# A change to a kernel

A Trainium2 kernel in raw Bass. Each change is traced through the code before it is run; then its result is given, and at the end why.

## The inputs

The reference program's inputs, by name, type and shape:

~~~text
x: float32 [32, 128, 128]
ctx_1024: float32 [32, 128, 128]
mask_BxS2_bf1: bool [32, 128]
mask_BxS_ik0: int32 [32, 128]
L0_xattn_Wq: float32 [128, 128]
L0_xattn_bq: float32 [128]
L0_xattn_Wk: float32 [128, 128]
L0_xattn_bk: float32 [128]
L0_xattn_Wv: float32 [128, 128]
L0_xattn_bv: float32 [128]
L0_xattn_Wo: float32 [128, 128]
L0_xattn_bo: float32 [128]
L0_ffn_w_gate: float32 [128, 8]
L0_ffn_w1: float32 [8, 128, 512]
L0_ffn_w2: float32 [8, 512, 128]
L1_xattn_Wq: float32 [128, 1024]
L1_xattn_Wkv: float32 [128, 2048]
L1_xattn_Wout: float32 [1024, 128]
L1_xattn_bout: float32 [128]
L1_ffn_w1: float32 [128, 512]
L1_ffn_b1: float32 [512]
L1_ffn_w2: float32 [512, 128]
L1_ffn_b2: float32 [128]
~~~

## The kernel

This version passes the check below. Parts that the changes do not touch are left out, as marked.

~~~python
import concourse.bass as bass
from concourse import mybir
from contextlib import ExitStack
FP32 = mybir.dt.float32
FP32R = mybir.dt.float32r
BF16 = mybir.dt.bfloat16
U8 = mybir.dt.uint8
U32 = mybir.dt.uint32
I32 = mybir.dt.int32
ALU = mybir.AluOpType
ACT = mybir.ActivationFunctionType
AXX = mybir.AxisListType.X
NB = 32
P = 128
NH = 16
G = 4
NU = NH // G
DH0 = P // NH
DH1 = 64
INNER = NH * DH1
PAIRS = INNER // P
NE = 8
HC = 4
REPS = 4
TILE = 2 * P
REGION = NB * P + TILE
MAX_TILES = 2 * NB * P // TILE + NE
EPS = 1e-5
FILL0 = 1e8
FILL1 = 1e6
def bf16_parts(value):
    import numpy as np
    parts, rest = [], np.float32(value)
    for _ in range(3):
        bits = np.array([rest], np.float32).view(np.uint32)
        part = ((bits + 0x7FFF + ((bits >> 16) & 1)) & 0xFFFF0000).astype(np.uint32).view(np.float32)[0]
        parts.append(float(part))
        rest = np.float32(rest - part)
    return parts
def over_steps(engine, step, first, last, ahead, behind=2):
    loop_start = (behind + 1) // 2
    loop_end = (NB - 1 - ahead) // 2
    for n in range(first, 2 * loop_start):
        step(n, n % 2)
    with engine.Fori(loop_start, loop_end) as i:
        step(i * 2, 0)
        step(i * 2 + 1, 1)
    for n in range(2 * loop_end, last + 1):
        step(n, n % 2)
def exists(m):
    return not isinstance(m, int) or 0 <= m < NB
def loads(m, p):
    return 8 * (m - p) + 16
def is_first(n):
    return isinstance(n, int) and n == -1
def wait(engine, semaphore, value):
    if isinstance(value, int) and value <= 0:
        return
    engine.wait_ge(semaphore, value)
def build(nc, x, ctx_in, mask_keys, mask_queries, wq0, bq0, wk0, bk0, wv0, bv0, wo0, bo0,
          gate_w, moe_w1, moe_w2, wq1, wkv1, wout1, bout1, ffn_w1, ffn_b1, ffn_w2, ffn_b2, out, c_dram, xs, ys):
    ctx = ExitStack()
    with ctx:
        def sb(name, shape, dt=FP32):
            return ctx.enter_context(nc.sbuf_tensor(name, shape, dt))
        def sem(name):
            return ctx.enter_context(nc.semaphore(name))
        ctx.enter_context(nc.allow_non_contiguous_dma(reason="small bias and weight layouts"))
        bank = [ctx.enter_context(nc.psum_tensor(f"bank{i}", [P, 512], FP32)) for i in range(8)]
        S_BANK, T_BANK = bank[0:2], bank[2:4]
        Y_BANK = (bank[4], bank[5], bank[6], bank[4])
# ... lines 72 to 82 left out
        zero = sb("zero", [P, P])
        X = sb("X", [P, NB, P])
# ... lines 85 to 91 left out
        brow_f = sb("brow_f", [1, 5, 3, P])
        brow_b = sb("brow_b", [1, 4, 3, P], BF16)
        brow = sb("brow", [P, 4, P], BF16)
        mk_bc = sb("mk_bc", [P, NB * P], U8)
        mk3 = sb("mk3", [3, NB * P], U8)
        mk_rows = sb("mk_rows", [P, NB * P], BF16)
# ... lines 98 to 101 left out
        YT = sb("YT", [P, 2, NH, P])
        VZ = YT
        KT1, QT1 = YT[:, :, 0:PAIRS, :], YT[:, :, PAIRS:, :]
        wqk1 = sb("wqk1", [P, 2, INNER])
        wv1 = sb("wv1", [P, INNER])
        wout = sb("wout", [P, PAIRS, P])
        gw = sb("gw", [P, NE])
        w1 = sb("w1", [P, NE, HC * P])
        w2 = sb("w2", [P, NE, HC, P])
        f1 = sb("f1", [P, HC * P])
        f2 = sb("f2", [P, HC, P])
        fb1 = sb("fb1", [P, HC])
# ... lines 114 to 117 left out
        XN = sb("XN", [P, 2, P])
        CX = sb("CX", [P, 2, P])
        XCT = sb("XCT", [P, 2, 2, P])
        QF = sb("QF", [P, 2, NU, P])
        HF = sb("HF", [P, 2, NU, P])
        QS = sb("QS", [P, 2, NU, P], FP32R)
        QC, KC, PARTS = QF[:, 0, 0, :], QF[:, 1, 0, :], HF[:, 0, :, :]
        KBD = sb("KBD", [P, 2, NU, G, P], FP32R)
        wide = sb("wide", [P, 2 * 2 * PAIRS, P])
        XK = wide[:, 0:2, :]
        V1 = wide[:, 0:2 * PAIRS, :].rearrange("p (a k) s -> p a (k s)", a=2).rearrange("p a (h d) -> p a h d", h=NH)
        OT = wide[:, 2 * PAIRS:, :].rearrange("p (a k) s -> p a k s", a=2)
        OT0 = sb("OT0", [P, 2, P])
        RB = sb("RB", [P, P])
# ... lines 132 to 134 left out
        PR = sb("PR", [P, NU, G * P])
        PT = sb("PT", [P, 2, G * P])
        PTC = w1[:, 0:NU, :]
        XND = sb("XND", [P, P])
        XDT = sb("XDT", [P, P])
        H = sb("H", [P, 2, HC, P])
# ... lines 141 to 161 left out
        slot = sb("slot", [P, 2, NB], U32)
        XL, XT, YB = (PR[:, k, 0:TILE].rearrange("p (h s) -> p h s", h=2) for k in range(3))
        gidx = sb("gidx", [P, 2, 2], U32)
        GY = QF[:, 0, :, :].rearrange("p (a i) s -> p a i s", a=2)
        acc = QF[:, 1, 0:2, :]
        ld_bias, ld_mask, ld_w0, ld_w1, ld_ffn = (sem(s) for s in ("ld_bias", "ld_mask", "ld_w0", "ld_w1", "ld_ffn"))
        ld_bqk, ld_gate, ld_x0, ld_x1, ld_x, ld_w2, ld_mq = (
            sem(s) for s in ("ld_bqk", "ld_gate", "ld_x0", "ld_x1", "ld_x", "ld_w2", "ld_mq"))
        const_ready, pool_self, dve_self = (sem(s) for s in ("const_ready", "pool_self", "dve_self"))
        set_pe, set_copy, rows_moved, bd_zeroed = (sem(s) for s in ("set_pe", "set_copy", "rows_moved", "bd_zeroed"))
        rows_zeroed = sem("rows_zeroed")
        c_ready, c_stored = (sem(s) for s in ("c_ready", "c_stored"))
        wq_scaled = sem("wq_scaled")
        parts_ready, out_stored = sem("parts_ready"), [sem("out_stored0"), sem("out_stored1")]
        def wait_apart(engine, *counts):
            counts = [(s, v if isinstance(v, int) else engine.to_reg(v)) for s, v in counts]
            engine.wait_ge(const_ready, 1)
            for s, v in counts:
                wait(engine, s, v)
        def names(prefix, words):
            return {w: sem(f"{prefix}_{w}") for w in words.split()}
# ... lines 183 to 185 left out
        rt = names("rt", "stat var veps rstd xn kept tr xct lg lgc top8 topi tope hot chosen cnt place next picked slots "
                         "placed sc0 sc1 zeroed counts tiles final gap egap")
# ... lines 188 to 191 left out
        x_v = x.rearrange("b s d -> s b d")
        flat_mask = mask_keys.rearrange("b s -> (b s)")
        def norm_dve_stats(dve, s, prev_x, m, p):
            if prev_x is not None:
                wait(dve, prev_x, m + 1)
            nc.vector.bn_stats(stats[:, p, :], X[:, m, :]).then_inc(s["stat"], 1)
            wait_apart(dve, (s["stat"], m + 1), (s["rstd"], m - 1))
            nc.vector.bn_aggr(mv[:, p, :], stats[:, p, :]).then_inc(s["var"], 1)
        def norm_pool(pool, s, m, p):
            p = 2 if s is d or s is rt else p
            wait_apart(pool, (s["var"], m + 1))
            nc.gpsimd.tensor_scalar(veps[:, p, :], mv[:, p, 1:2], EPS, None, ALU.add).then_inc(s["veps"], 1)
            wait(pool, s["veps"], m + 1)
            wait(pool, s["xn"], m if s is d or s is rt else m - 1)
            nc.gpsimd.tensor_tensor(rstd[:, p, :], veps[:, p, :], expo[:], ALU.pow).then_inc(s["rstd"], 1)
        def norm_dve_apply(dve, s, m, p):
            wait(dve, s["rstd"], m + 1)
            wait(dve, s["tr"], m - 1)
            nc.vector.tensor_scalar(XN[:, p, :], X[:, m, :], mv[:, p, 0:1], rstd[:, p, :],
                                    ALU.subtract, ALU.mult).then_inc(s["xn"], 1)
        def norm_alone_stats(dve, s, prev, m):
            wait_apart(dve, (prev, m + 1))
            nc.vector.bn_stats(stats[:, 2, :], X[:, bass.ds(m, 1), :].rearrange("p o d -> p (o d)")).then_inc(s["stat"], 1)
            wait_apart(dve, (s["stat"], m + 1), (s["rstd"], m))
            nc.vector.bn_aggr(mv[:, 2, :], stats[:, 2, :]).then_inc(s["var"], 1)
        def norm_alone_apply(dve, s, m):
            wait(dve, s["rstd"], m + 1)
            wait(dve, s["tr"], m)
            if s is rt:
                wait(dve, s["kept"], m)
            nc.vector.tensor_scalar(XND[:], X[:, bass.ds(m, 1), :].rearrange("p o d -> p (o d)"), mv[:, 2, 0:1],
                                    rstd[:, 2, :], ALU.subtract, ALU.mult).then_inc(s["xn"], 1)
        def load_ctx(sp, s, m, p):
            wait(sp, s["tr"], m - 1)
            sp.dma_start(CX[:, p, :], ctx_in[m]).then_inc(s[f"ctx{p}"], 16)
        def zero_last_tile(engine, e):
            fill = engine.value_load(fill_row[0:1, e:e + 1], min_val=e * REGION, max_val=e * REGION + NB * P)
            engine.dma_start(xs[bass.ds(fill, TILE), :].rearrange("(k p) d -> p k d", p=P),
                             zero[:].unsqueeze(1).broadcast_to([P, 2, P])).then_inc(rt["zeroed"], 16)
        def scale_pool(pool, s, m, p, g):
            wait(pool, s["rd"], NU * m + g + 1)
            unit = PR[:, g, :].rearrange("p (j k) -> p j k", j=G)
            nc.gpsimd.tensor_tensor(unit, unit, rden[:, p, G * g:G * g + G].unsqueeze(2).broadcast_to([P, G, P]),
                                    ALU.mult).then_inc(s["nm"], 1)
        def diagonal(p):
            first = VZ[:, p, :, 0:DH0]
            (row, (step, count), inner) = first.ap
            return bass.AP(first.tensor, first.offset, [row, [step + DH0, count], inner])
        def spread(m_parity, operand):
            base = 2 * 4 * P * m_parity + 4 * P * operand
            return ys[base:base + 4 * P, :]
        def slots(n, p):
            q = 1 - p
            return [((n, p, k), (n - 1, q, k + 2) if k < 2 else (n, p, k - 2), (n - 1, q, k + 1) if k < 3 else (n, p, 0))
                    for k in range(NU)]
        @block.sync
        def _(sp):
            for src, i in ((wq0, 0), (wk0, 1)):
                sp.dma_start(nat0[:, i, :], src).then_inc(ld_w0, 16)
            sp.dma_start(X[:, 0:2, :], x_v[:, 0:2, :]).then_inc(ld_x0, 16)
            def early_loads(n):
                if n == -3:
                    for i, src in enumerate((bq0, bk0)):
                        sp.dma_start(bqk[:, i:i + 1], src.unsqueeze(1)).then_inc(ld_bqk, 16)
                    sp.dma_start(mk_bc[:, 0:4 * P], flat_mask[0:4 * P].partition_broadcast(P)).then_inc(ld_mask, 16)
                    sp.dma_start(mk3[:], flat_mask.partition_broadcast(3)).then_inc(ld_mask, 16)
                    for src, i in ((wv0, 2), (wo0, 3)):
                        sp.dma_start(nat0[:, i, :], src).then_inc(ld_w2, 16)
                    sp.dma_start(gw[:], gate_w).then_inc(ld_gate, 16)
                if n == -2:
                    sp.wait_ge(const_ready, 1)
                    sp.wait_ge(rows_zeroed, 1)
                    sp.wait_ge(parts_ready, 1)
                    for r in range(3):
                        sp.dma_start(brow[r:r + 1, :, :], brow_b[0:1, :, r, :]).then_inc(rows_moved, 16)
                if n == -1:
                    sp.dma_start(X[:, 8:20, :], x_v[:, 8:20, :]).then_inc(ld_x, 16)
                    sp.dma_start(mk_bc[:, 4 * P:], flat_mask[4 * P:].partition_broadcast(P)).then_inc(ld_x, 16)
                if n == 0:
                    sp.dma_start(X[:, 20:, :], x_v[:, 20:, :]).then_inc(ld_x, 16)
                    sp.dma_start(mq_i[:], mask_queries).then_inc(ld_mq, 16)
                if n == 1:
                    sp.dma_start(w1[:], moe_w1.rearrange("e d h -> d e h")).then_inc(ld_ffn, 16)
                if n == 2:
                    sp.dma_start(w2[:], moe_w2.rearrange("e (c p) d -> p e c d", p=P)).then_inc(ld_ffn, 16)
                if n == 3:
                    for t, src in ((wqk1[:, 0, :], wq1), (wqk1[:, 1, :], wkv1[:, 0:INNER]), (wv1[:], wkv1[:, INNER:]),
                                   (wout[:], wout1.rearrange("(c p) d -> p c d", p=P))):
                        sp.dma_start(t, src).then_inc(ld_w1, 16)
                    sp.dma_start(f1[:], ffn_w1).then_inc(ld_ffn, 16)
                    sp.dma_start(f2[:], ffn_w2.rearrange("(c p) d -> p c d", p=P)).then_inc(ld_ffn, 16)
                    sp.dma_start(fb1[:], ffn_b1.rearrange("(c p) -> p c", p=P)).then_inc(ld_ffn, 16)
                    sp.dma_start(ys[2 * NB * P:, :].rearrange("(k p) d -> p k d", p=P),
                                 zero[:].unsqueeze(1).broadcast_to([P, 2 * NE, P])).then_inc(rt["zeroed"], 16)
            def step0(n, p):
                if exists(n + 1):
                    m = n + 1
                    if isinstance(n, int) and m < 2:
                        sp.wait_ge(bd_zeroed, m + 1)
                    wait_apart(sp, (a["kw"], 16 * (m + 1)), (a["s"], NU * (m - 1)))
                    for j in range(G):
                        rows = spread(1 - p, 1).rearrange("(g j x) s -> j x g s", g=NU, j=G)[j]
                        sp.dma_start(KBD[32 * j:32 * j + 32, 1 - p, :, j, :].bitcast(FP32), rows).then_inc(a["bd"], 16)
                    wait_apart(sp, (a["qw"], 32 * (m + 1)))
                    sp.dma_start(QS[:, 1 - p, :, :].bitcast(FP32),
                                 spread(1 - p, 0).rearrange("(g x) s -> x g s", g=NU)).then_inc(a["qs"], 16)
                if exists(n + 3):
                    load_ctx(sp, a, n + 3, 1 - p)
                if isinstance(n, int):
                    early_loads(n)
                if exists(n + 2):
                    m = n + 2
                    wait_apart(sp, (a["kl"], m + 1), (a["bd"], 16 * G * (m - 1)))
                    sp.dma_start(spread(p, 1).rearrange("(c o i) s -> c o i s", o=2, i=2),
                                 PARTS[:, 0:2, :].unsqueeze(1).broadcast_to([P, 2, 2, P])).then_inc(a["kw"], 16)
                    wait_apart(sp, (a["ql"], m + 1), (a["qs"], 16 * (m - 1)))
                    for o in range(2):
                        sp.dma_start(spread(p, 0).rearrange("(c o i) s -> o c i s", o=2, i=2)[o],
                                     PARTS[:, 2 + o, :].unsqueeze(1).broadcast_to([P, 2, P])).then_inc(a["qw"], 16)
            over_steps(sp, step0, -3, NB, 3, 4)
            sp.wait_ge(c_ready, 1)
            sp.dma_start(c_dram, mq_b[:]).then_inc(c_stored, 16)
            sp.wait_ge(c_stored, 16)
            sp.wait_ge(rows_zeroed, 5)
            sp.wait_ge(rows_zeroed, 3)
            sp.wait_ge(rt["counts"], 1)
            for e in range(NE // 2):
# ... lines 319 to 322 left out
            sp.wait_ge(rt["sc1"], NB * 16)
            sp.wait_ge(rt["zeroed"], (NE + 1) * 16)
            for e in range(NE):
                shift = sp.value_load(row_shift[0:1, e:e + 1], min_val=0, max_val=e * REGION)
# ... lines 327 to 334 left out
            def step1(n, p):
                if exists(n + 2):
                    load_ctx(sp, c, n + 2, p)
                if exists(n + 1):
                    wait(sp, c["s"], NU * n)
                    for half in range(2):
                        sp.dma_start(c_rows[DH1 * half:DH1 * half + 3, 1 - p, :], c_dram[n + 1]).then_inc(c[f"mask{1 - p}"], 16)
                if exists(n - 2):
                    wait(sp, d["x"], n - 1)
                    sp.dma_start(out[n - 2], acc[:, p, :]).then_inc(out_stored[p], 16)
# ... lines 345 to 348 left out
        def _(pool):
            nc.gpsimd.memset(ident[:], 0.0).then_inc(pool_self, 1)
            nc.gpsimd.memset(patt[0:1, 3:], 0.0)
            for k in range(3):
# ... lines 353 to 355 left out
            pool.wait_ge(pool_self, 1)
            nc.gpsimd.affine_select(out=ident[:], in_=ident[:], compare_op=ALU.not_equal, fill=1.0, base=0,
                                    pattern=[[-1, P]], channel_multiplier=1).then_inc(const_ready, 1)
            nc.gpsimd.memset(ones3[:], 1.0)
            nc.gpsimd.memset(brow[:], 0.0).then_inc(rows_zeroed, 1)
            flat_kbd = KBD[:].rearrange("p a g j s -> p a (g j s)").bitcast(FP32)
            nc.gpsimd.memset(mk_rows[:].bitcast(FP32), 0.0).then_inc(rows_zeroed, 1)
            nc.gpsimd.memset(flat_kbd[:, 0, :], 0.0).then_inc(bd_zeroed, 1)
            nc.gpsimd.memset(flat_kbd[:, 1, :], 0.0).then_inc(bd_zeroed, 1)
            def late_constants(n):
                if n == -2:
                    nc.gpsimd.memset(zero[:], 0.0).then_inc(rows_zeroed, 1)
                    nc.gpsimd.iota(iota_e[:], [[1, NE]], base=0, channel_multiplier=0, allow_small_or_imprecise_dtypes=True)
                    nc.gpsimd.iota(iota_t[:], [[TILE, NB - 1]], base=TILE, channel_multiplier=0, allow_small_or_imprecise_dtypes=True)
                    nc.gpsimd.memset(onesb[:], 1.0)
                    nc.gpsimd.memset(upper[:], 1.0).then_inc(pool_self, 1)
                    nc.gpsimd.iota(next_row[:], [[REGION, NE]], base=0, channel_multiplier=0, allow_small_or_imprecise_dtypes=True)
                    nc.gpsimd.iota(region[:], [[REGION, NE]], base=0, channel_multiplier=0, allow_small_or_imprecise_dtypes=True)
                    pool.wait_ge(pool_self, 2)
                    nc.gpsimd.affine_select(out=upper[:], in_=upper[:], compare_op=ALU.is_gt, fill=0.0, base=0,
                                            pattern=[[1, P]], channel_multiplier=-1).then_inc(rows_zeroed, 1)
                if n == 1:
                    nc.gpsimd.memset(ones_row[:], 1.0)
                    nc.gpsimd.memset(c_rows[:], 0.0).then_inc(rows_zeroed, 1)
            def step0(n, p):
                if exists(n - 1):
                    wait_apart(pool, (a["rd"], n), (a["rt"], n - 1))
                    nc.gpsimd.tensor_copy(RB[:].rearrange("p (h d) -> p h d", h=NH),
                                          rden[:, 1 - p, :].unsqueeze(2).broadcast_to([P, NH, DH0])).then_inc(a["rb"], 1)
                if exists(n - 2):
                    norm_pool(pool, rt, n - 2, p)
                if exists(n + 3):
                    norm_pool(pool, a, n + 3, 1 - p)
                if isinstance(n, int):
                    late_constants(n)
                for k in (1, 2):
                    if exists(n - 4):
                        wait_apart(pool, (rt["placed"], n - 3), (rt["kept"], n - 3))
                        nc.gpsimd.indirect_dma_start(xs, bass.IndirectOffsetOnAxis(scat_idx[:, p, k - 1:k], 0), XK[:, p, :],
                                                     None).then_inc(rt[f"sc{p}"], 16)
                if exists(n - 2):
                    wait_apart(pool, (rt["xn"], n - 1), *([(rt[f"sc{p}"], 2 * loads(n - 4, p))] if exists(n - 4) else []))
                    nc.gpsimd.tensor_copy(XK[:, p, :], XND[:]).then_inc(rt["kept"], 1)
# ... lines 399 to 428 left out
        def _(act):
# ... lines 430 to 432 left out
            def read_xct(s, m, p, both, free_sem, free_count):
                M_BANK = M2_BANK if s is a else bank[7]
                act.wait_ge(s["tr"], m + 1)
                wait(act, free_sem, free_count)
                k = 2 if both else 1
                nc.scalar.activation(XCT[:, p, 0:k, :], M_BANK[:, 0:k * P].rearrange("p (k s) -> p k s", k=k),
                                     ACT.Copy).then_inc(s["xct"], 1)
            def exponentials(s, m, p, g):
                wait_apart(act, (s["mx"], NU * m + g + 1), (s["t"], NU * (m - 1) + g + 1))
                for j in range(G):
                    h = G * g + j
                    last = nc.scalar.activation(PR[:, g, j * P:(j + 1) * P], S_BANK[g % 2][:, j * P:(j + 1) * P], ACT.Exp,
                                                bias=nmx[:, p, h:h + 1], accum_out=den[:, p, h:h + 1])
                last.then_inc(s["e"], 1)
            def read_PT(s, m, g):
                act.wait_ge(s["t"], NU * m + g + 1)
                wait(act, s["pv"], NU * (m - 1) + g + 1 if s is c else NU * m + g - 1)
                nc.scalar.activation(PTC[:, g, :] if s is c else PT[:, g % 2, :], T_BANK[g % 2][:], ACT.Copy).then_inc(s["pt1"], 1)
            def step0(n, p):
                q, m, l = 1 - p, n + 1, n + 2
                if exists(l):
                    read_xct(a, l, p, True, a["v0"], l - 1)
                if exists(n):
                    exponentials(a, n, p, 0)
                if exists(l):
                    act.wait_ge(a["qc"], l + 1)
                    wait(act, a["qw"], 32 * l)
                    nc.scalar.activation(PARTS[:, 2, :].bitcast(FP32R), QC, ACT.Copy).then_inc(a["qh"], 1)
                if exists(n - 1):
                    read_PT(a, n - 1, 3)
                if exists(n):
                    exponentials(a, n, p, 1)
                if exists(n - 1):
                    act.wait_ge(a["pv"], NU * n)
                    wait(act, a["o"], n - 2)
                    nc.scalar.activation(OT0[:, q, :], bank[6][:, 0:P], ACT.Copy).then_inc(a["oT"], 1)
                if exists(n):
                    exponentials(a, n, p, 2)
                if exists(n):
                    read_PT(a, n, 1)
                    exponentials(a, n, p, 3)
                if exists(m):
                    act.wait_ge(a["v0"], m + 1)
                    wait(act, a["pv"], NU * (m - 1))
                    nc.scalar.activation(diagonal(q), bank[4][:, 2 * P:3 * P].rearrange("p (h d) -> p h d", h=NH),
                                         ACT.Copy).then_inc(a["vc"], 1)
# ... lines 479 to 496 left out
                def read_v(half):
                    act.wait_ge(c["v"], 2 * m + half + 1)
                    wait(act, c["pv"], NU * (m - 1))
                    nc.scalar.activation(V1[:, q, 8 * half:8 * half + 8, :], bank[5 + half][:].rearrange("p (h d) -> p h d", h=8),
                                         ACT.Copy).then_inc(c["vc"], 1)
                def read_heads(half):
                    act.wait_ge(c["pv"], NU * (n - 1) + 2 * half + 2)
                    wait(act, c["o"], n - 2)
                    nc.scalar.activation(OT[:, q, 4 * half:4 * half + 4, :].rearrange("p c s -> p (c s)"), bank[5 + half][:],
                                         ACT.Copy).then_inc(c["oT"], 1)
# ... lines 507 to 528 left out
        def _(dve):
            chain = [0]
            def link(ins):
                chain[0] += 1
                ins.then_inc(dve_self, 1)
                dve.wait_ge(dve_self, chain[0])
            link(nc.vector.memset(VZ[:], 0.0))
            def weights_and_masks(n):
                if n == -3:
                    dve.wait_ge(ld_bias, 64)
                    link(nc.vector.tensor_copy(brow_b[:, :, 0, :], brow_f[:, 0:4, 0, :]))
                    link(nc.vector.tensor_tensor(brow_f[:, 0:4, 1, :], brow_f[:, 0:4, 0, :], brow_b[:, :, 0, :], ALU.subtract))
                    link(nc.vector.tensor_copy(brow_b[:, :, 1, :], brow_f[:, 0:4, 1, :]))
                    nc.vector.tensor_tensor(brow_b[:, :, 2, :], brow_f[:, 0:4, 1, :], brow_b[:, :, 1, :],
                                            ALU.subtract).then_inc(parts_ready, 1)
                    dve.wait_ge(ld_x0, 16)
                if n == -2:
                    dve.wait_ge(set_pe, 1)
                    nc.vector.tensor_copy(wqkT[:].rearrange("p i c -> p (i c)"), bank[1][:, 0:2 * P]).then_inc(set_copy, 1)
                    dve.wait_ge(ld_bqk, 32)
                    dve.wait_ge(ld_mask, 32)
                    link(nc.vector.tensor_scalar(bqk[:, 0:1], bqk[:, 0:1], float(DH0) ** -0.5, None, ALU.mult))
                if n == -1:
                    dve.wait_ge(set_pe, 2)
                    nc.vector.tensor_copy(wv0T[:], bank[2][:, 0:P])
                    nc.vector.tensor_copy(wo0T[:], bank[2][:, P:2 * P])
                    link(nc.vector.tensor_copy(pcol[:], bank[2][:, 2 * P:2 * P + 1]))
                    dve.wait_ge(rows_zeroed, 2)
                    nc.vector.tensor_scalar(mk_rows[0:3, 0:4 * P], mk3[:, 0:4 * P], -1.0, pcol[0:3, 0:1],
                                            ALU.add, ALU.mult).then_inc(set_copy, 1)
                    dve.wait_ge(ld_x1, 16)
                if n == 1:
                    nc.vector.tensor_scalar(mk_rows[0:3, 4 * P:], mk3[:, 4 * P:], -1.0, pcol[0:3, 0:1],
                                            ALU.add, ALU.mult).then_inc(set_copy, 1)
                if n == 2:
                    dve.wait_ge(ld_x, 48)
                    dve.wait_ge(rows_zeroed, 4)
                if n == 3:
                    dve.wait_ge(ld_mq, 16)
                    link(nc.vector.tensor_scalar(mq_f[:, 0, :], mq_i[:], -1.0, 1.0, ALU.mult, ALU.add))
                    link(nc.vector.tensor_scalar(mq_f[:, 1, :], mq_f[:, 0, :], -FILL1, None, ALU.mult))
                    link(nc.vector.tensor_copy(mq_b[:, 0, :], mq_f[:, 1, :]))
                    link(nc.vector.tensor_tensor(mq_f[:, 2, :], mq_f[:, 1, :], mq_b[:, 0, :], ALU.subtract))
                    link(nc.vector.tensor_copy(mq_b[:, 1, :], mq_f[:, 2, :]))
                    nc.vector.tensor_tensor(mq_b[:, 2, :], mq_f[:, 2, :], mq_b[:, 1, :], ALU.subtract).then_inc(c_ready, 1)
            def row_max(s, m, p, g):
                dve.wait_ge(s["s"], NU * m + g + 1)
                nc.vector.tensor_reduce(nmx[:, p, G * g:G * g + G], S_BANK[g % 2][:].rearrange("p (j k) -> p j k", j=G),
                                        AXX, ALU.max, negate=True).then_inc(s["mx"], 1)
            def sums_reciprocal(s, m, p, g):
                dve.wait_ge(s["e"], NU * m + g + 1)
                nc.vector.reciprocal(rden[:, p, G * g:G * g + G], den[:, p, G * g:G * g + G]).then_inc(s["rd"], 1)
            def read_PT(s, m, g):
                dve.wait_ge(s["t"], NU * m + g + 1)
                wait(dve, s["pv"], NU * (m - 1) + g + 1 if s is c else NU * m + g - 1)
                nc.vector.tensor_copy(PTC[:, g, :] if s is c else PT[:, g % 2, :], T_BANK[g % 2][:]).then_inc(s["pt0"], 1)
            def step0(n, p):
                q, l = 1 - p, n + 2
# ... lines 587 to 600 left out
                    nc.vector.tensor_tensor(picked[:], hot1[:], place[:].unsqueeze(1).broadcast_to([P, 2, NE]),
                                            ALU.mult).then_inc(rt["picked"], 1)
                if exists(n - 2):
                    norm_alone_stats(dve, rt, a["x"], n - 2)
                if exists(n + 3):
                    norm_dve_stats(dve, a, None, n + 3, q)
                if exists(l):
                    dve.wait_ge(a["kq"], l + 1)
                    nc.vector.scalar_tensor_tensor(KC, bank[4][:, 0:P], bqk[:, 1:2], mk_bc[:, bass.ds(l * P, P)],
                                                   ALU.add, ALU.mult).then_inc(a["kc"], 1)
                    wait(dve, a["qh"], l)
                    nc.vector.tensor_scalar(QC, bank[4][:, P:2 * P], float(DH0) ** -0.5, bqk[:, 0:1],
                                            ALU.mult, ALU.add).then_inc(a["qc"], 1)
                if exists(n):
                    row_max(a, n, p, 1)
                if exists(l):
# ... lines 617 to 619 left out
                    dve.wait_ge(a["kh"], l + 1)
                    nc.vector.tensor_tensor(PARTS[:, 1, :].bitcast(FP32R), KC, PARTS[:, 0, :], ALU.subtract).then_inc(a["kl"], 1)
                    dve.wait_ge(a["qh"], l + 1)
                    wait(dve, a["qw"], 32 * l)
                    nc.vector.tensor_tensor(PARTS[:, 3, :].bitcast(FP32R), QC, PARTS[:, 2, :], ALU.subtract).then_inc(a["ql"], 1)
                if exists(n):
                    row_max(a, n, p, 2)
# ... lines 627 to 645 left out
                if exists(n - 3):
                    wait_apart(dve, (rt["topi"], n - 2))
                    nc.vector.tensor_copy(tope[:, :, bass.ds(n - 3, 1)], topi[:, 0:2].unsqueeze(2)).then_inc(rt["tope"], 1)
                if exists(n - 3):
                    wait(dve, rt["tope"], n - 2)
                    nc.vector.tensor_tensor(hot1[:], iota_e[:].unsqueeze(1).broadcast_to([P, 2, NE]),
                                            tope[:, :, bass.ds(n - 3, 1)].broadcast_to([P, 2, NE]), ALU.is_equal).then_inc(rt["hot"], 1)
                if exists(n):
                    read_PT(a, n, 0)
# ... lines 655 to 668 left out
                if exists(n + 3):
                    norm_dve_apply(dve, a, n + 3, q)
                if exists(n - 1):
                    dve.wait_ge(a["o"], n)
                    xrow = X[:, bass.ds(n - 1, 1), :].rearrange("p o d -> p (o d)")
                    nc.vector.tensor_tensor(xrow, M2_BANK[:, 0:P], xrow, ALU.add).then_inc(a["x"], 1)
            over_steps(dve, step0, -3, NB + 3, 3, 4)
            dve.wait_ge(rt["slots"], NB)
            dve.wait_ge(rt["next"], NB)
            dve.wait_ge(a["x"], NB)
            e_axis = iota_e[:].unsqueeze(1).broadcast_to([P, NB, NE])
            nc.vector.tensor_copy(fill_row[:], next_row[:]).then_inc(rt["counts"], 1)
            nc.vector.tensor_tensor(gap[:], topv[:, 1, :], topv[:, 0, :], ALU.subtract).then_inc(rt["gap"], 1)
            link(nc.vector.tensor_tensor(place[:], next_row[:], region[:], ALU.subtract))
            span = route[3].rearrange("p n e -> p e n")[:, :, 0:NB - 1]
# ... lines 684 to 721 left out
                def read_y(g):
                    dve.wait_ge(c["y"], NU * m + g + 1)
                    wait(dve, c["s"], NU * (m - 1))
                    nc.vector.tensor_copy(YT[:, q, G * g:G * g + G, :].rearrange("p h s -> p (h s)"),
                                          Y_BANK[g][:]).then_inc(c["yc"], 1)
                def add_experts(i, done):
                    xrow = X[:, bass.ds(n + 2, 1), :].rearrange("p o d -> p (o d)")
                    nc.vector.scalar_tensor_tensor(xrow, GY[:, p, i, :], gate[:, i, bass.ds(n + 2, 1)], xrow,
                                                   ALU.mult, ALU.add).then_inc(mix[done], 1)
# ... lines 731 to 790 left out
        def _(pe):
# ... lines 792 to 797 left out
            def late_weights(n):
                if n == -2:
                    pe.wait_ge(set_copy, 1)
                if n == -1:
                    pe.wait_ge(ld_w2, 32)
                    for i in range(2):
                        nc.tensor.transpose(bank[2][:, i * P:(i + 1) * P], nat0[:, 2 + i, :], ident[:])
                    mm(bank[2][:, 2 * P:2 * P + 1], patt[:], one1[:], start=True, stop=True).then_inc(set_pe, 1)
                if n == 3:
                    pe.wait_ge(ld_gate, 16)
                    pe.wait_ge(set_copy, 3)
                    pe.wait_ge(rows_zeroed, 4)
            def transpose_in(s, m, p, both, m_free, m_count):
                M_BANK = M2_BANK if s is a else bank[7]
                pe.wait_ge(s["xn"], m + 1)
                if both:
                    pe.wait_ge(s[f"ctx{p}"], loads(m, p))
                wait(pe, m_free, m_count)
                last = nc.tensor.transpose(M_BANK[:, 0:P], XN[:, p, :], ident[:])
                if both:
                    last = nc.tensor.transpose(M_BANK[:, P:2 * P], CX[:, p, :], ident[:])
                last.then_inc(s["tr"], 1)
            def transpose_unit(s, m, g):
                wait(pe, s["e"] if s is a else s["nm"], NU * m + g + 1)
                wait(pe, s[f"pt{g % 2}"], 2 * m + g // 2)
                for j in range(G):
                    last = nc.tensor.transpose(T_BANK[g % 2][:, j * P:(j + 1) * P], PR[:, g, j * P:(j + 1) * P], ident[:])
                last.then_inc(s["t"], 1)
            def step0(n, p):
# ... lines 827 to 829 left out
                def scores(m, p, g):
                    waits = [(a["e"], NU * m + g - 1)]
                    if g == 0:
                        waits += [(a["qs"], 16 * (m + 1)), (a["bd"], 16 * G * (m + 1))]
                    wait_apart(pe, *waits)
                    mm(S_BANK[g % 2][:].rearrange("p (j k) -> p j k", j=G), ones3[:],
                       mk_rows[:, bass.ds(m * P, P)].unsqueeze(1).broadcast_to([P, G, P]), start=True, stop=False,
                       skip_group_check=True)
                    mm(S_BANK[g % 2][:], QS[:, p, g, :], KBD[:, p, g, :, :].rearrange("p j s -> p (j s)"),
                       start=False, stop=True, skip_group_check=True).then_inc(a["s"], 1)
                def values(m, p, g):
                    wait(pe, a[f"pt{g % 2}"], 2 * m + g // 2 + 1)
                    if g == 0:
                        pe.wait_ge(a["vc"], m + 1)
                        wait(pe, a["oT"], m)
                    for j in range(G):
                        h = G * g + j
                        last = mm(bank[6][:, 0:P], VZ[:, p, h, :], PT[:, g % 2, j * P:(j + 1) * P],
                                  start=(h == 0), stop=(h == NH - 1))
                    last.then_inc(a["pv"], 1)
                def project():
                    pe.wait_ge(a["xct"], l + 1)
                    wait(pe, a["vc"], n + 1)
                    mm(bank[4][:, 0:P], wqkT[:, 1, :], XCT[:, p, 1, :], start=True, stop=True)
                    mm(bank[4][:, P:2 * P], wqkT[:, 0, :], XCT[:, p, 0, :], start=True, stop=True).then_inc(a["kq"], 1)
                for k, (scored, turned, used) in enumerate(slots(n, p)):
# ... lines 856 to 882 left out
                        nc.tensor.transpose(M2_BANK[:, 2 * P:3 * P], RB[:], ident[:]).then_inc(a["rt"], 1)
                    if k == 3 and exists(m):
                        if isinstance(n, int) and n == -1:
                            pe.wait_ge(set_copy, 2)
                            pe.wait_ge(rows_moved, 48)
                        pe.wait_ge(a["qc"], min(l + 1, NB) if isinstance(n, int) else l + 1)
                        mm(bank[4][:, 2 * P:3 * P], XCT[:, q, 1, :], wv0T[:], start=True, stop=False)
                        mm(bank[4][:, 2 * P:3 * P], ones3[:], brow[:, 0, :], start=False, stop=True).then_inc(a["v0"], 1)
                    if k == 0 and exists(l):
                        project()
                    if k == 3 and exists(n - 1):
                        wait(pe, a["oN"], n)
                        if exists(l):
                            pe.wait_ge(a["xct"], l + 1)
                        else:
                            wait(pe, a["x"], n - 1)
                        mm(M2_BANK[:, 0:P], OT0[:, q, :], wo0T[:], start=True, stop=False)
                        mm(M2_BANK[:, 0:P], ones3[:], brow[:, 1, :], start=False, stop=True).then_inc(a["o"], 1)
            over_steps(pe, step0, -3, NB + 3, 3, 4)
            pe.wait_ge(ld_ffn, 80)
            def transpose_tile(t):
                pe.wait_ge(b["xl"], t * 16 + 16)
                for k in range(2):
                    last = nc.tensor.transpose(bank[2][:, k * P:(k + 1) * P], XL[:, k, :], ident[:])
                last.then_inc(b["tr"], 1)
            pe.wait_ge(rt["tiles"], 1)
            starts = [pe.value_load(tile_start[0:1, e:e + 1], min_val=0, max_val=MAX_TILES) for e in range(NE + 1)]
            transpose_tile(0)
            for e in range(NE):
                with pe.Fori(starts[e], starts[e + 1]) as t:
                    pe.wait_ge(b["xt"], t + 1)
                    for k in range(2):
                        pe.wait_ge(b[f"hr{k}"], t)
                        for i in range(HC):
                            last = mm(bank[k][:, i * P:(i + 1) * P], w1[:, e, i * P:(i + 1) * P], XT[:, k, :], start=True, stop=True)
                        last.then_inc(b[f"h{k}"], 1)
                    transpose_tile(t + 1)
                    for k in range(2):
                        pe.wait_ge(b[f"hr{k}"], t + 1)
                        pe.wait_ge(b[f"yc{k}"], t)
                        for i in range(HC):
                            last = mm(bank[4 + k][:, 0:P], H[:, k, i, :], w2[:, e, i, :], start=(i == 0), stop=(i == HC - 1))
                        last.then_inc(b[f"y{k}"], 1)
            total = starts[NE]
            pe.wait_ge(wq_scaled, 1)
            pe.wait_ge(rows_zeroed, 5)
            def step1(n, p):
                q, m = 1 - p, n + 1
                def project_v(half):
                    if exists(n - 1):
                        wait(pe, c["oT"], 2 * (n - 1) + half + 1)
                    else:
                        pe.wait_ge(c["yc"], NU * m + half + 2)
                    mm(bank[5 + half][:], XCT[:, q, 1, :], wv1[:, 512 * half:512 * half + 512], start=True, stop=True).then_inc(c["v"], 1)
# ... lines 937 to 1038 left out
_INS = ["x", "ctx_1024", "mask_BxS2_bf1", "mask_BxS_ik0", "L0_xattn_Wq", "L0_xattn_bq", "L0_xattn_Wk", "L0_xattn_bk",
        "L0_xattn_Wv", "L0_xattn_bv", "L0_xattn_Wo", "L0_xattn_bo", "L0_ffn_w_gate", "L0_ffn_w1", "L0_ffn_w2",
        "L1_xattn_Wq", "L1_xattn_Wkv", "L1_xattn_Wout", "L1_xattn_bout", "L1_ffn_w1", "L1_ffn_b1", "L1_ffn_w2", "L1_ffn_b2"]
def kernel(**inputs):
# ... lines 1043 to 1047 left out
    for name in _INS:
        a = _np.ascontiguousarray(inputs[name])
        arrays[f"in_{name}_dram"] = a
        args.append(nc.dram_tensor(f"in_{name}_dram", a.shape, mybir.dt.from_np(a.dtype), kind="ExternalInput").ap())
    args.append(nc.dram_tensor("out_0_dram", (NB, P, P), FP32, kind="ExternalOutput").ap())
    args.append(nc.dram_tensor("query_mask_parts", (NB, 3, P), BF16, kind="Internal").ap())
    for name, rows in (("expert_inputs", NE * REGION), ("expert_outputs", MAX_TILES * TILE)):
        args.append(nc.dram_tensor(name, (rows, P), FP32, kind="Internal").ap())
# ... lines 1056 to 1059 left out
~~~

## The check

Each version is built for the chip and then run in the instruction-level simulator with its race detector on. The run must end, and the outputs must be finite and agree with the reference within bounds. A version can fail by a data race, a semaphore race, a deadlock, NaN or inf, wrong values, a read of memory that it has not written, or a refusal by the build. The simulator fills memory that was never written with NaN and refuses most reads of bytes that still belong to an earlier tile.

## Change 1, to the kernel above

~~~diff
--- before.py
+++ after.py
@@ -37,14 +37,20 @@
         parts.append(float(part))
         rest = np.float32(rest - part)
     return parts
-def over_steps(engine, step, first, last, ahead, behind=2):
+def over_steps(engine, step, first, last, ahead, behind=2, between=None):
     loop_start = (behind + 1) // 2
     loop_end = (NB - 1 - ahead) // 2
     for n in range(first, 2 * loop_start):
         step(n, n % 2)
-    with engine.Fori(loop_start, loop_end) as i:
-        step(i * 2, 0)
-        step(i * 2 + 1, 1)
+    cuts = list(range(loop_start, loop_end, 3)) + [loop_end] if between else [loop_start, loop_end]
+    for k, (low, high) in enumerate(zip(cuts, cuts[1:])):
+        if between:
+            between(k)
+        with engine.Fori(low, high) as i:
+            step(i * 2, 0)
+            step(i * 2 + 1, 1)
+    if between:
+        between(len(cuts) - 1)
     for n in range(2 * loop_end, last + 1):
         step(n, n % 2)
 def exists(m):
@@ -165,8 +171,8 @@
         GY = QF[:, 0, :, :].rearrange("p (a i) s -> p a i s", a=2)
         acc = QF[:, 1, 0:2, :]
         ld_bias, ld_mask, ld_w0, ld_w1, ld_ffn = (sem(s) for s in ("ld_bias", "ld_mask", "ld_w0", "ld_w1", "ld_ffn"))
-        ld_bqk, ld_gate, ld_x0, ld_x1, ld_x, ld_w2, ld_mq = (
-            sem(s) for s in ("ld_bqk", "ld_gate", "ld_x0", "ld_x1", "ld_x", "ld_w2", "ld_mq"))
+        ld_bqk, ld_gate, ld_x0, ld_x1, ld_x2, ld_x3, ld_mk, ld_w2, ld_mq = (
+            sem(s) for s in ("ld_bqk", "ld_gate", "ld_x0", "ld_x1", "ld_x2", "ld_x3", "ld_mk", "ld_w2", "ld_mq"))
         const_ready, pool_self, dve_self = (sem(s) for s in ("const_ready", "pool_self", "dve_self"))
         set_pe, set_copy, rows_moved, bd_zeroed = (sem(s) for s in ("set_pe", "set_copy", "rows_moved", "bd_zeroed"))
         rows_zeroed = sem("rows_zeroed")
@@ -246,9 +252,9 @@
                     for k in range(NU)]
         @block.sync
         def _(sp):
+            sp.dma_start(X[:, 0:2, :], x_v[:, 0:2, :]).then_inc(ld_x0, 16)
             for src, i in ((wq0, 0), (wk0, 1)):
                 sp.dma_start(nat0[:, i, :], src).then_inc(ld_w0, 16)
-            sp.dma_start(X[:, 0:2, :], x_v[:, 0:2, :]).then_inc(ld_x0, 16)
             def early_loads(n):
                 if n == -3:
                     for i, src in enumerate((bq0, bk0)):
@@ -258,31 +264,40 @@
                     for src, i in ((wv0, 2), (wo0, 3)):
                         sp.dma_start(nat0[:, i, :], src).then_inc(ld_w2, 16)
                     sp.dma_start(gw[:], gate_w).then_inc(ld_gate, 16)
-                if n == -2:
-                    sp.wait_ge(const_ready, 1)
-                    sp.wait_ge(rows_zeroed, 1)
-                    sp.wait_ge(parts_ready, 1)
-                    for r in range(3):
-                        sp.dma_start(brow[r:r + 1, :, :], brow_b[0:1, :, r, :]).then_inc(rows_moved, 16)
                 if n == -1:
-                    sp.dma_start(X[:, 8:20, :], x_v[:, 8:20, :]).then_inc(ld_x, 16)
-                    sp.dma_start(mk_bc[:, 4 * P:], flat_mask[4 * P:].partition_broadcast(P)).then_inc(ld_x, 16)
+                    sp.dma_start(mk_bc[:, 4 * P:12 * P], flat_mask[4 * P:12 * P].partition_broadcast(P)).then_inc(ld_mk, 16)
                 if n == 0:
-                    sp.dma_start(X[:, 20:, :], x_v[:, 20:, :]).then_inc(ld_x, 16)
+                    sp.dma_start(X[:, 8:14, :], x_v[:, 8:14, :]).then_inc(ld_x2, 16)
+                if n == 1:
+                    sp.dma_start(X[:, 14:20, :], x_v[:, 14:20, :]).then_inc(ld_x2, 16)
+                if n == 2:
+                    sp.dma_start(mk_bc[:, 12 * P:], flat_mask[12 * P:].partition_broadcast(P)).then_inc(ld_x3, 16)
                     sp.dma_start(mq_i[:], mask_queries).then_inc(ld_mq, 16)
-                if n == 1:
-                    sp.dma_start(w1[:], moe_w1.rearrange("e d h -> d e h")).then_inc(ld_ffn, 16)
-                if n == 2:
-                    sp.dma_start(w2[:], moe_w2.rearrange("e (c p) d -> p e c d", p=P)).then_inc(ld_ffn, 16)
                 if n == 3:
-                    for t, src in ((wqk1[:, 0, :], wq1), (wqk1[:, 1, :], wkv1[:, 0:INNER]), (wv1[:], wkv1[:, INNER:]),
-                                   (wout[:], wout1.rearrange("(c p) d -> p c d", p=P))):
-                        sp.dma_start(t, src).then_inc(ld_w1, 16)
+                    sp.dma_start(X[:, 20:26, :], x_v[:, 20:26, :]).then_inc(ld_x3, 16)
+            def late_loads(k):
+                if k == 0:
+                    sp.dma_start(X[:, 26:, :], x_v[:, 26:, :]).then_inc(ld_x3, 16)
+                if k in (0, 2):
+                    half = 4 * (k // 2)
+                    sp.dma_start(w1[:, half:half + 4, :], moe_w1[half:half + 4].rearrange("e d h -> d e h")).then_inc(ld_ffn, 16)
+                if k in (1, 3):
+                    half = 4 * (k // 2)
+                    sp.dma_start(w2[:, half:half + 4, :, :],
+                                 moe_w2[half:half + 4].rearrange("e (c p) d -> p e c d", p=P)).then_inc(ld_ffn, 16)
+                if k == 1:
+                    sp.dma_start(ys[2 * NB * P:, :].rearrange("(k p) d -> p k d", p=P),
+                                 zero[:].unsqueeze(1).broadcast_to([P, 2 * NE, P])).then_inc(rt["zeroed"], 16)
+                    sp.dma_start(fb1[:], ffn_b1.rearrange("(c p) -> p c", p=P)).then_inc(ld_ffn, 16)
+                if k == 2:
                     sp.dma_start(f1[:], ffn_w1).then_inc(ld_ffn, 16)
                     sp.dma_start(f2[:], ffn_w2.rearrange("(c p) d -> p c d", p=P)).then_inc(ld_ffn, 16)
-                    sp.dma_start(fb1[:], ffn_b1.rearrange("(c p) -> p c", p=P)).then_inc(ld_ffn, 16)
-                    sp.dma_start(ys[2 * NB * P:, :].rearrange("(k p) d -> p k d", p=P),
-                                 zero[:].unsqueeze(1).broadcast_to([P, 2 * NE, P])).then_inc(rt["zeroed"], 16)
+                if k == 3:
+                    for t, src in ((wqk1[:, 0, :], wq1), (wqk1[:, 1, :], wkv1[:, 0:INNER])):
+                        sp.dma_start(t, src).then_inc(ld_w1, 16)
+                if k == 4:
+                    for t, src in ((wv1[:], wkv1[:, INNER:]), (wout[:], wout1.rearrange("(c p) d -> p c d", p=P))):
+                        sp.dma_start(t, src).then_inc(ld_w1, 16)
             def step0(n, p):
                 if exists(n + 1):
                     m = n + 1
@@ -308,7 +323,12 @@
                     for o in range(2):
                         sp.dma_start(spread(p, 0).rearrange("(c o i) s -> o c i s", o=2, i=2)[o],
                                      PARTS[:, 2 + o, :].unsqueeze(1).broadcast_to([P, 2, P])).then_inc(a["qw"], 16)
-            over_steps(sp, step0, -3, NB, 3, 4)
+                if isinstance(n, int) and n == -2:
+                    sp.wait_ge(rows_zeroed, 1)
+                    sp.wait_ge(parts_ready, 1)
+                    for r in range(3):
+                        sp.dma_start(brow[r:r + 1, :, :], brow_b[0:1, :, r, :]).then_inc(rows_moved, 16)
+            over_steps(sp, step0, -3, NB, 3, 4, late_loads)
             sp.wait_ge(c_ready, 1)
             sp.dma_start(c_dram, mq_b[:]).then_inc(c_stored, 16)
             sp.wait_ge(c_stored, 16)
@@ -359,11 +379,12 @@
             nc.gpsimd.memset(ones3[:], 1.0)
             nc.gpsimd.memset(brow[:], 0.0).then_inc(rows_zeroed, 1)
             flat_kbd = KBD[:].rearrange("p a g j s -> p a (g j s)").bitcast(FP32)
-            nc.gpsimd.memset(mk_rows[:].bitcast(FP32), 0.0).then_inc(rows_zeroed, 1)
             nc.gpsimd.memset(flat_kbd[:, 0, :], 0.0).then_inc(bd_zeroed, 1)
-            nc.gpsimd.memset(flat_kbd[:, 1, :], 0.0).then_inc(bd_zeroed, 1)
             def late_constants(n):
+                if n == -3:
+                    nc.gpsimd.memset(mk_rows[:].bitcast(FP32), 0.0).then_inc(rows_zeroed, 1)
                 if n == -2:
+                    nc.gpsimd.memset(flat_kbd[:, 1, :], 0.0).then_inc(bd_zeroed, 1)
                     nc.gpsimd.memset(zero[:], 0.0).then_inc(rows_zeroed, 1)
                     nc.gpsimd.iota(iota_e[:], [[1, NE]], base=0, channel_multiplier=0, allow_small_or_imprecise_dtypes=True)
                     nc.gpsimd.iota(iota_t[:], [[TILE, NB - 1]], base=TILE, channel_multiplier=0, allow_small_or_imprecise_dtypes=True)
@@ -532,15 +553,19 @@
                 chain[0] += 1
                 ins.then_inc(dve_self, 1)
                 dve.wait_ge(dve_self, chain[0])
-            link(nc.vector.memset(VZ[:], 0.0))
+            nc.vector.memset(VZ[:, 0], 0.0)
+            def bias_rows():
+                dve.wait_ge(ld_bias, 64)
+                link(nc.vector.tensor_copy(brow_b[:, :, 0, :], brow_f[:, 0:4, 0, :]))
+                link(nc.vector.tensor_tensor(brow_f[:, 0:4, 1, :], brow_f[:, 0:4, 0, :], brow_b[:, :, 0, :], ALU.subtract))
+                link(nc.vector.tensor_copy(brow_b[:, :, 1, :], brow_f[:, 0:4, 1, :]))
+                nc.vector.tensor_tensor(brow_b[:, :, 2, :], brow_f[:, 0:4, 1, :], brow_b[:, :, 1, :],
+                                        ALU.subtract).then_inc(parts_ready, 1)
+            def late_inputs(k):
+                if k == 1:
+                    dve.wait_ge(ld_x3, 48)
             def weights_and_masks(n):
                 if n == -3:
-                    dve.wait_ge(ld_bias, 64)
-                    link(nc.vector.tensor_copy(brow_b[:, :, 0, :], brow_f[:, 0:4, 0, :]))
-                    link(nc.vector.tensor_tensor(brow_f[:, 0:4, 1, :], brow_f[:, 0:4, 0, :], brow_b[:, :, 0, :], ALU.subtract))
-                    link(nc.vector.tensor_copy(brow_b[:, :, 1, :], brow_f[:, 0:4, 1, :]))
-                    nc.vector.tensor_tensor(brow_b[:, :, 2, :], brow_f[:, 0:4, 1, :], brow_b[:, :, 1, :],
-                                            ALU.subtract).then_inc(parts_ready, 1)
                     dve.wait_ge(ld_x0, 16)
                 if n == -2:
                     dve.wait_ge(set_pe, 1)
@@ -557,13 +582,16 @@
                     nc.vector.tensor_scalar(mk_rows[0:3, 0:4 * P], mk3[:, 0:4 * P], -1.0, pcol[0:3, 0:1],
                                             ALU.add, ALU.mult).then_inc(set_copy, 1)
                     dve.wait_ge(ld_x1, 16)
+                if n == 0:
+                    link(nc.vector.memset(VZ[:, 1], 0.0))
                 if n == 1:
                     nc.vector.tensor_scalar(mk_rows[0:3, 4 * P:], mk3[:, 4 * P:], -1.0, pcol[0:3, 0:1],
                                             ALU.add, ALU.mult).then_inc(set_copy, 1)
                 if n == 2:
-                    dve.wait_ge(ld_x, 48)
+                    dve.wait_ge(ld_mk, 16)
                     dve.wait_ge(rows_zeroed, 4)
                 if n == 3:
+                    dve.wait_ge(ld_x2, 32)
                     dve.wait_ge(ld_mq, 16)
                     link(nc.vector.tensor_scalar(mq_f[:, 0, :], mq_i[:], -1.0, 1.0, ALU.mult, ALU.add))
                     link(nc.vector.tensor_scalar(mq_f[:, 1, :], mq_f[:, 0, :], -FILL1, None, ALU.mult))
@@ -604,6 +632,8 @@
                     norm_alone_stats(dve, rt, a["x"], n - 2)
                 if exists(n + 3):
                     norm_dve_stats(dve, a, None, n + 3, q)
+                if isinstance(n, int) and n == -2:
+                    bias_rows()
                 if exists(l):
                     dve.wait_ge(a["kq"], l + 1)
                     nc.vector.scalar_tensor_tensor(KC, bank[4][:, 0:P], bqk[:, 1:2], mk_bc[:, bass.ds(l * P, P)],
@@ -672,7 +702,7 @@
                     dve.wait_ge(a["o"], n)
                     xrow = X[:, bass.ds(n - 1, 1), :].rearrange("p o d -> p (o d)")
                     nc.vector.tensor_tensor(xrow, M2_BANK[:, 0:P], xrow, ALU.add).then_inc(a["x"], 1)
-            over_steps(dve, step0, -3, NB + 3, 3, 4)
+            over_steps(dve, step0, -3, NB + 3, 3, 4, late_inputs)
             dve.wait_ge(rt["slots"], NB)
             dve.wait_ge(rt["next"], NB)
             dve.wait_ge(a["x"], NB)
~~~

### Trace

1. The diff, hunk by hunk.
- `over_steps`: gains `between`, which cuts the Fori into pieces of three iterations.
- Semaphores: `ld_x` becomes `ld_x2`, `ld_x3`, `ld_mk`.
- SP start: the `X[:, 0:2, :]` load moves first.
- `early_loads`/`late_loads`: X, `mk_bc`, `mq_i`, w1, w2, f1, f2, fb1, wqk1, wv1, wout and the `ys` tail are split or moved (`ld_ffn`, `ld_w1`, `rt["zeroed"]`).
- SP `step0`: the `brow` moves go to the end of n = -2; a `const_ready` wait is dropped.
- Pool: the `mk_rows` memset goes to n = -3, and KBD half 1 to n = -2.
- DVE: the VZ memset is halved, `bias_rows` moves to n = -2, and the waits on X and mask loads change.

2. Loop cuts. With ahead 3 and behind 4, `loop_start` = 5 // 2 = 2 and `loop_end` = 28 // 2 = 14. `cuts` is [2, 5, 8, 11, 14]. `between(0)` runs before n = 4, then 1 before 10, 2 before 16, 3 before 22, and 4 before 28. The steps still cover 4 to 27 once each. ACT, Pool and PE do not pass `between`, so any such call keeps the single loop. `late_loads` reaches each k from 0 to 4 exactly once.

3. Is X loaded before each read? `norm_dve_stats` reads block n+3. Blocks 8 to 19 arrive under `ld_x2` (two DMAs, 32), and `dve.wait_ge(ld_x2, 32)` runs at n = 3, when block 6 is read. Blocks 20 to 31 arrive under `ld_x3`. Its three DMAs are the mask tail at n = 2, X 20:26 at n = 3 and X 26: at k = 0, total 48. `dve.wait_ge(ld_x3, 48)` runs before n = 10, where block 13 is next. Both waits ask for the whole total, so no subset can meet them.

4. `mk_bc`: KC reads block n+2. Blocks 4 to 11 come under `ld_mk`, whose 16 is awaited at n = 2 (block 4). Block 12 is first read at n = 10, just after the `ld_x3` wait. This closes. `ld_mq` is issued at SP n = 2 and awaited at DVE n = 3. Could that be a cycle? SP at n = 2 first needs `a["s"]` at 8, `qw` at 128 and, for `load_ctx` of block 5, `tr` at 4. These rest on scores of block 1, on the parts of block 3 (DVE n = 1) and on `xn` of block 3 (DVE n = 0). None rests on DVE n = 3.

5. Pool counts. `rows_zeroed` still rises in the order brow 1, mk_rows 2, zero 3, upper 4, c_rows 5. DVE waits for 2 at n = -1 before writing `mk_rows`. The new memset sits after `norm_pool` of block 0, which needs only DVE's `var` from n = -3. `bd_zeroed` reaches 2 at Pool n = -2. SP asks for 2 at n = 0 (m = 1) before it fills KBD half 1. Both orders hold, with no cycle.

6. `brow`. `bias_rows` runs on DVE at n = -2 before KC of block 0, each dependent step linked through `dve_self`. SP waits there for `kl` and `ql` of block 0, which come later on DVE, then for `parts_ready`. PE's `rows_moved` wait of 48 is at n = -1. The projection that `kl` needs is PE's at n = -2, so there is no cycle. The dropped `const_ready` wait is repeated by `wait_apart(sp, (a["kl"], ...))`.

7. VZ. The half-0 memset carries no increment now. Does ACT's `diagonal(0)` write follow it? ACT waits `a["v0"]` ≥ 1; PE raised that after `a["qc"]`, which DVE increments well after the memset. The Trainium skill (VectorE) says that a held DVE instruction starts only after earlier ones finish and that ACT/DVE queues are strict FIFO, but it warns that the drain is not a visibility fence for same-engine reads. Here the reader is another engine, and several linked DVE instructions lie between. Half 1 is zeroed with a link at n = 0. ACT writes it after `v0` ≥ 2, which PE gives after `qc` ≥ 3, and DVE issues that `qc` after the linked memset. The call of `weights_and_masks` is in left-out lines; its n = -3 wait must precede the stats of block 0, which puts it before KC.

8. `ys` tail and `zeroed`. The tail still adds 16, and SP still waits (NE + 1) * 16 = 144 for 9 DMAs. `zero` was filled at Pool n = -2, long before k = 1. Rows 8192 to 10239 are 16 * P, apart from the spread area of rows 0 to 2047. `ld_w1` still has four DMAs, 64 in all.

9. `ld_ffn`. Before the change the increments were w1, w2, f1, f2 and fb1: 5 × 16 = 80, and PE has `pe.wait_ge(ld_ffn, 80)`, the full total. After the change, in issue order:
- k = 0: w1 experts 0–3, 16
- k = 1: w2 experts 0–3, 32; fb1, 48
- k = 2: w1 experts 4–7, 64; f1, 80; f2, 96
- k = 3: w2 experts 4–7, 112

The printed PE line is outside every hunk, so it still asks for 80.

10. Does 80 identify the data? Any five of the seven completions, or partial sums of 16 increments from several, can add up to 80, unless something orders the loads. The Trainium skill (DMA: Bandwidth & Descriptors) says that completion is not FIFO per issuing engine and that DMAs in flight sharing one semaphore let a wait pass before an earlier one has landed. Even with completion in issue order, f1 would make the 80 and w2 experts 4–7 would be outstanding.

11. Does something else order PE after the w2 load? No printed SP line waits on `ld_ffn`. `b["xl"]` counts the tile loads, and `rt["tiles"]` is another semaphore. PE later reads `w2[:, e, i, :]` for e = 4 to 7 with only that wait behind it. In time the load is issued before n = 22 and PE's wait comes after n = 35, so the bytes are very likely there and the values right. The ordering is what is missing: the increments from 80 to 112 are unordered with the wait. Waits on `ld_ffn` in the left-out ACT lines are unseen.

12. Forecast. X, masks, KBD, `brow` and VZ close, and the deadlock questions close. The remaining fault is the stale total 80 against 112, present on every schedule. It shows first at the wait itself, as a count that different DMA increments can meet; the data race on w2 would follow at the matmuls behind that wait. Wrong values are unlikely because of the long gap. A semaphore race is expected.

Verdict before the run: it fails with a semaphore race (chance of passing: 6 in 100).

### Result

The version failed with a data race.

~~~text
RaceCondition: Single-core race (core 0)
READ(w2) without proper synchronization with prior op WRITE(w2) that updates ld_ffn to 112, but this READ only waited on ld_ffn >= 96.
Prior Instruction I-448 :  SP DMACopy out=[dt.float32@w2_set+2048:[[4096, 128], [128, 16], [1, 128]]] in=[dt.float32@in_L0_ffn_w2_dram_set+262144:[[512, 32], [16384, 16], [1, 512]]] queue=qSPDynamicHW mode=Copy oob_is_err=True cce_op=AluOpType.bypass single_packet=False dst_dge_shape=(262144, 4, 512, 16, 1048576, 32, 0, 1) ant_dge_precooked=False  update:S[ld_ffn]+=16
Current Instruction I-6721 :  PE Matmult wait:S[b_yc0]>=R[PE_PE___fori_6694_i_snap_6697] out=[dt.float32@bank4_set:[[512, 128], [1, 128]]] in=[dt.float32@w2_set+2048:[[4096, 128], [1, 128]], dt.float32@H_set:[[1024, 128], [1, 128]]] start_tensor_calc=True stop_tensor_calc=False tile_size=(128, 128) tile_position=(0, 0) 
~~~

## Trying a fix

Steps 9 to 11: `w2_set+2048` is expert 4, whose load raises `ld_ffn` to 112. PE's printed wait asks 80; the message's 96 likely rests on a left-out wait. Moving the two extra increments to another semaphore, awaited in full, restores the old total for every wait.

~~~diff
--- before.py
+++ after.py
@@ -172,6 +172,6 @@
         acc = QF[:, 1, 0:2, :]
         ld_bias, ld_mask, ld_w0, ld_w1, ld_ffn = (sem(s) for s in ("ld_bias", "ld_mask", "ld_w0", "ld_w1", "ld_ffn"))
-        ld_bqk, ld_gate, ld_x0, ld_x1, ld_x2, ld_x3, ld_mk, ld_w2, ld_mq = (
-            sem(s) for s in ("ld_bqk", "ld_gate", "ld_x0", "ld_x1", "ld_x2", "ld_x3", "ld_mk", "ld_w2", "ld_mq"))
+        ld_bqk, ld_gate, ld_x0, ld_x1, ld_x2, ld_x3, ld_mk, ld_w2, ld_mq, ld_moe = (
+            sem(s) for s in ("ld_bqk", "ld_gate", "ld_x0", "ld_x1", "ld_x2", "ld_x3", "ld_mk", "ld_w2", "ld_mq", "ld_moe"))
         const_ready, pool_self, dve_self = (sem(s) for s in ("const_ready", "pool_self", "dve_self"))
         set_pe, set_copy, rows_moved, bd_zeroed = (sem(s) for s in ("set_pe", "set_copy", "rows_moved", "bd_zeroed"))
@@ -281,9 +281,11 @@
                 if k in (0, 2):
                     half = 4 * (k // 2)
-                    sp.dma_start(w1[:, half:half + 4, :], moe_w1[half:half + 4].rearrange("e d h -> d e h")).then_inc(ld_ffn, 16)
+                    sp.dma_start(w1[:, half:half + 4, :], moe_w1[half:half + 4].rearrange("e d h -> d e h")).then_inc(
+                        ld_moe if k == 0 else ld_ffn, 16)
                 if k in (1, 3):
                     half = 4 * (k // 2)
                     sp.dma_start(w2[:, half:half + 4, :, :],
-                                 moe_w2[half:half + 4].rearrange("e (c p) d -> p e c d", p=P)).then_inc(ld_ffn, 16)
+                                 moe_w2[half:half + 4].rearrange("e (c p) d -> p e c d", p=P)).then_inc(
+                                     ld_moe if k == 1 else ld_ffn, 16)
                 if k == 1:
                     sp.dma_start(ys[2 * NB * P:, :].rearrange("(k p) d -> p k d", p=P),
@@ -931,4 +933,5 @@
             over_steps(pe, step0, -3, NB + 3, 3, 4)
             pe.wait_ge(ld_ffn, 80)
+            pe.wait_ge(ld_moe, 32)
             def transpose_tile(t):
                 pe.wait_ge(b["xl"], t * 16 + 16)
~~~

`ld_ffn` now counts `fb1`, `f1`, `f2` and the second halves of `w1` and `w2`: 80 again. `ld_moe` counts the first halves, 32. PE awaits both totals before any expert matmul, so every load precedes its read. One more semaphore is taken. A left-out wait above 80, suggested by the 96, remains the main risk, along with faults in the later phase that this race hid. Chance of passing: 82 in 100.

The patched version passed the check.

The run confirms that awaiting all seven loads closes the race; the patched version was not run on a chip. It cures the fault and keeps every split load, at the price of one more semaphore. Raising the count in `pe.wait_ge(ld_ffn, 80)` to 112 was another repair to try; left-out waits on `ld_ffn` could need the same. The try's guess that the 96 rests on a left-out wait does not hold. The message's 112 is the sum of the seven printed loads, and the printed loads raise `ld_ffn` only to 80 both before the change and in the patched version, so a wait for 96 could not have been met in either, and both passed. The printed lines do not explain the 96. The hunks were not tested apart.

## Why change 1 failed

The rule is the one that step 10 cites: of the counts of a semaphore, only the full one shows that all the DMAs sharing it have landed. Before the change, five loads shared `ld_ffn`, so the PE wait asked for the whole total and protected every expert matmul. The load is issued before step 22 and read after step 35, so stale data is unlikely on a chip (not run).

The trace in hindsight. Steps 9 and 11 found the pair and the counts. Step 12 chose the wrong class: "It shows first at the wait itself, as a count that different DMA increments can meet". The check accepted that wait and objected at the first uncovered read, which step 11 already had: `w2[:, e, i, :]` with "only that wait behind it". Step 11 weighs the uncounted increments against the wait alone; such an increment is also safe when it is ordered after the increments that the wait counted. A wait below the writer's count in front of a read leaves an unordered memory access unless something else orders the read after the write.

Step 10's "Any five of the seven completions" did not decide this check.

Step 7 leans on the held-instruction rule, which holds an instruction only under conditions such as a changed start quadrant, and does not show them for the VZ memset. The strict FIFO that it credits to VectorE's page is in the Trainium skill's TensorE page. Its placing of the half-1 memset before that block's `qc` has no printed call site. The run faults neither place.

To carry over. When a change splits loads that share one semaphore, recount the total and compare it with every wait on that semaphore. If a wait falls short and the check accepts the wait itself, name the buffer whose load lies above it and its first reader, and expect the race there unless something else orders that reader after the load.
